# A change to a kernel

A Trainium2 kernel in raw Bass. Each change is traced through the code before it is run; then its result is given, and at the end why.

## The inputs

From the reference program:

~~~python
kernel_name = 'mk_recurrent_d1_jaxref_r4_d7a39b'
~~~

The reference program's inputs, by name, type and shape:

~~~text
L0_attn_hidden_states: float32 [4, 1024, 512]
L0_attn_w_qkvz: float32 [6144, 512]
L0_attn_w_ba: float32 [32, 512]
L0_attn_conv_w: float32 [4096, 4]
L0_attn_dt_bias: float32 [16]
L0_attn_A_log: float32 [16]
L0_attn_norm_weight: float32 [128]
L0_attn_w_out: float32 [512, 2048]
L0_ffn_w_router: float32 [512]
L0_ffn_b_router: float32 []
L0_ffn_norm1_w: float32 [512]
L0_ffn_wv: float32 [512, 512]
L0_ffn_bv: float32 [512]
L0_ffn_wo: float32 [512, 512]
L0_ffn_norm2_w: float32 [512]
L0_ffn_w_gate: float32 [512, 1408]
L0_ffn_w_up: float32 [512, 1408]
L0_ffn_w_down: float32 [1408, 512]
~~~

## The kernel

This version passes the check below. Parts that the changes do not touch are left out, as marked.

~~~python
from contextlib import ExitStack
import numpy as np
import concourse.bass as bass
from concourse import mybir
ALU = mybir.AluOpType
ACT = mybir.ActivationFunctionType
F32 = mybir.dt.float32
F16 = mybir.dt.float16
P = 128
BATCH, T, D = 4, 1024, 512
KT = D // P
FF = 1408
FT = FF // P
NUM_K, NUM_V, TAPS = 8, 16, 4
REP = NUM_V // NUM_K
GROUPS = 2
GK, GV = NUM_K // GROUPS, NUM_V // GROUPS
ROWS_K = 2 * P + 2 * REP * P
GROWS = GK * ROWS_K
HALO = TAPS - 1
PADT = T + HALO
TILE = 256
# ... lines 23 to 29 stand in the diff
BODY_TILES = T // TILE
BODY_CHUNKS = BODY_TILES * CPT
UNITS = BODY_CHUNKS * NB
LEVELS = 7
HALVES = 2
HALF = HEADS // HALVES
PIPE = 3
# ... lines 37 to 39 left out
RMS_EPS = 1e-6
L2_EPS = 1e-6
SCALE = float(P) ** -0.5
C_ID, C_GT, C_ONE, C_LE = range(4)
# ... lines 44 to 46 left out
def constants():
    r = np.arange(P)
    c, m = np.zeros((P, N_CONST, P), np.float32), np.zeros((P, N_MASK, P), np.float16)
    c[:, C_ID] = m[:, M_ID] = np.eye(P)
# ... lines 51 to 53 left out
    c[:, C_ONE] = 1.0
    for i in range(KPB):
        m[:, M_LT + i] = SCALED * (r[:, None] < r[None, :])
        m[:, M_LE + i] = r[:, None] <= r[None, :]
    for lv in range(LEVELS):
        s = 1 << lv
        a, b = r[:, None] // s, r[None, :] // s
        off = (a // 2 == b // 2) & (a % 2 == 1) & (b % 2 == 0)
# ... lines 62 to 150 stand in the diff
            for j in range(NJ):
                dve.wait_ge(s["stat"], NJ * u + j + 1)
                dve.bn_aggr(mv[:, j, :], stats[:, j, :]).then_inc(s["mvs"], 1)
# ... lines 154 to 282 stand in the diff
                i = pe.matmul(bank[2 + f % 2][:], wg_sb[:, k, f * P:(f + 1) * P], h2t[:, u % 2, k, :], start=(k == 0), stop=(k == KT - 1))
            i.then_inc(s["g_ps"], 1)
            if n >= 2:
                pe.wait_ge(s["hid_sb"], n - 1 if f >= 2 else FT * u)
            for k in range(KT):
                i = pe.matmul(bank[4 + f % 2][:], wu_sb[:, k, f * P:(f + 1) * P], h2t[:, u % 2, k, :], start=(k == 0), stop=(k == KT - 1))
            i.then_inc(s["u_ps"], 1)
        def act_gate(act, u, f):
            n = FT * u + f
            act.wait_ge(s["g_ps"], n + 1)
            if f >= 2:
# ... lines 294 to 301 stand in the diff
            dve.wait_ge(s["u_ps"], n + 1)
            dve.wait_ge(s["g_act"], n + 1)
            if u and f == 0:
# ... lines 305 to 441 stand in the diff
    while len(order) < sum(map(len, streams)):
        could = []
        for i, stream in enumerate(streams):
            if at[i] < len(stream):
                after = needs(stream[at[i]])
                if all(a in end for a in after):
                    engine = length(stream[at[i]])[0][0]
                    could.append((max([free.get(engine, 0.0), behind[i]] + [end[a] for a in after]), i))
        first = min(could)[0]
        when, i = min((c for c in could if c[0] <= first + slack), key=lambda c: c[1])
        step = streams[i][at[i]]
# ... lines 453 to 458 left out
        at[i] += 1
        order.append(step)
    return order
def merged(*lists):
    at = [((i + 0.5) / len(steps), n, step) for n, steps in enumerate(lists) for i, step in enumerate(steps)]
    return [step for _, _, step in sorted(at, key=lambda x: x[:2])]
def attention(nc, bank, x, cst, masks, w_qkvz, w_ba, conv_w, dt_bias, a_log, norm_weight, w_out, xt_d, g_d, part_d, out):
    with ExitStack() as ctx:
        def sb(name, shape, dtype=F32):
            return ctx.enter_context(nc.sbuf_tensor(name, shape, dtype))
        def sem(name):
            return ctx.enter_context(nc.semaphore(name))
        con, mask = sb("con", [P, N_CONST, P]), sb("mask", [P, N_MASK, P], F16)
        ident, le, gt, ones = (con[:, i, :] for i in (C_ID, C_LE, C_GT, C_ONE))
# ... lines 473 to 478 left out
        mhalf = sb("mhalf2", [P, 16])
# ... lines 480 to 509 left out
        c_in, c_set = sem("c_in"), sem("c_set")
# ... lines 511 to 521 left out
        s = {n: sem("a_" + n) for n in names}
        first, last = s[names[0]].num, s[names[-1]].num
        def next_round():
            nc.gpsimd.sem_clear(range(first, last + 1))
            nc.all_engine_barrier()
        with nc.Block() as block:
            @block.sync
            def _(sp):
                sp.dma_start(con[:], cst).then_inc(c_in, 16)
                sp.dma_start(mask[:], masks).then_inc(c_in, 16)
                sp.dma_start(nw[:], norm_weight.rearrange("(p a) -> p a", a=1)).then_inc(c_in, 16)
                sp.wait_ge(c_in, 48)
            @block.vector
            def _(dve):
                dve.memset(mhalf[:], -0.5).then_inc(c_set, 1)
                dve.wait_ge(c_set, 1)
        def load_weights(g):
# ... lines 539 to 542 left out
            with nc.Block() as block:
                @block.sync
                def _(sp):
                    for n, (kind, r) in enumerate(loads):
                        if n >= 2:
                            sp.wait_ge(s["wtr_ps"], last_of[n - 2] + 1)
                        if kind == "in":
                            sp.dma_start(stage[n % 2].rearrange("p (a d) -> p a d", a=2), w_qkvz[bass.ds(g * GROWS + r * 2 * P, 2 * P), :].rearrange("(a p) d -> p a d", p=P)).then_inc(s[f"wrow{n % 2}_in"], 16)
                        elif kind == "out":
                            sp.dma_start(stage[n % 2], w_out[r * P:(r + 1) * P, bass.ds(g * (GV * P), GV * P)]).then_inc(s[f"wrow{n % 2}_in"], 16)
                        else:
                            sp.dma_start(stage[n % 2][0:4 * GK, 0:D], w_ba[bass.ds(g * (4 * GK), 4 * GK), :]).then_inc(s[f"wrow{n % 2}_in"], 16)
                    spans = [(0, GK, NUM_K * P, GK * P), (GK, 2 * GK, 0, GK * P), (2 * GK, 4 * GK, 2 * NUM_K * P, GV * P)]
                    for lo, hi, base, width in spans:
                        sp.dma_start(taps[:, lo:hi, :], conv_w[bass.ds(g * width + base, width), :].rearrange("(h p) t -> p h t", p=P)).then_inc(s["small_in"], 16)
                    sp.dma_start(dtb[:], dt_bias[bass.ds(g * GV, GV)].partition_broadcast(P)).then_inc(s["small_in"], 16)
                    sp.dma_start(neg_a[:], a_log[bass.ds(g * GV, GV)].partition_broadcast(P)).then_inc(s["small_in"], 16)
                    sp.wait_ge(s["small_in"], 80)
                @block.tensor
                def _(pe):
                    for i, (n, kind, r, part) in enumerate(steps):
                        pe.wait_ge(s[f"wrow{n % 2}_in"], 16 * (n // 2 + 1))
                        if i >= 2:
                            pe.wait_ge(s["wtr_sb"], i - 1)
                        rows = 4 * GK if kind == "ba" else P
                        for k in range(4):
                            c = (part * 4 + k) * P
                            t = pe.transpose(bank[i % 2][:, k * P:k * P + rows], stage[n % 2][0:rows, c:c + P], ident[0:rows, 0:rows])
                        t.then_inc(s["wtr_ps"], 1)
                @block.vector
                def _(dve):
                    for i, (n, kind, r, part) in enumerate(steps):
                        dve.wait_ge(s["wtr_ps"], i + 1)
                        src = bank[i % 2][:].rearrange("p (k c) -> p k c", k=4)
                        if kind == "in":
                            dve.tensor_copy(wt[:, :, (2 * r + part) * P:(2 * r + part + 1) * P], src).then_inc(s["wtr_sb"], 1)
                        elif kind == "out":
                            dve.tensor_copy(wot[:, part * 4:part * 4 + 4, r * P:(r + 1) * P], src).then_inc(s["wtr_sb"], 1)
                        else:
                            dve.tensor_copy(wba[:], src[:, :, 0:4 * GK]).then_inc(s["wtr_sb"], 1)
                    dve.wait_ge(s["nega"], 1)
                    dve.tensor_scalar(neg_a[:], neg_a[:], -1.0, None, ALU.mult).then_inc(s["nega"], 1)
                @block.scalar
                def _(act):
                    act.wait_ge(s["small_in"], 80)
                    act.activation(neg_a[:], neg_a[:], ACT.Exp).then_inc(s["nega"], 1)
# ... lines 589 to 612 left out
        fills = [step for step in tile_steps if step[0] in ("sums", "keys", "keys back", "values") or step[0] == "product" and step[2] == 0]
# ... lines 614 to 634 left out
        def pe_product(pe, q, par, i, k):
            kind, h = prods[i]
            n = q * NP + i
            if k == 0:
                if i == 0:
                    pe.wait_ge(s[f"x_in{par}"], 16 * (q // 2 + 1))
# ... lines 641 to 654 left out
        def act_product(act, q, par, i):
# ... lines 656 to 658 left out
            if kind in "kqv":
# ... lines 660 to 662 left out
                act.activation(raw[:, f % 2, :], b_p[:, 0:WIN], ACT.Copy).then_inc(s["pj_sb"], 1)
# ... lines 664 to 668 left out
            else:
                act.activation(ba[:, h].rearrange("p k s r -> p (k s r)"), b_p[:, 0:4 * GK], ACT.Copy).then_inc(s["pj_sb"], 1)
        def dve_conv(dve, q, par, i, tap):
            kind, h = feats[i]
            n = q * NF + i
            acc, src = feature(par, kind, h), raw[:, i % 2, tap:tap + TILE]
# ... lines 675 to 699 left out
            pool.tensor_tensor(sq[:], a, a, ALU.mult).then_inc(s["sq_sb"], 1)
# ... lines 701 to 708 left out
            b_tr = tile_bank("sums", j)
# ... lines 710 to 860 left out
        def act_gate(act, c):
            act.wait_ge(s["gc_ps"], c + 1)
            if c >= 2:
                act.wait_ge(s["s_sb"], NB * (c - 1))
                act.wait_ge(s["gs_sb"], 3 * (c - 1))
            act.activation(gex[:, c % 2].rearrange("p a h -> p (a h)"), b_a[:, 0:3 * GV], ACT.Exp).then_inc(s["gc_sb"], 1)
# ... lines 867 to 973 left out
        def each_head(pe, dst, lhsT, rhs, done=None, start=True, stop=True):
# ... lines 975 to 1069 left out
                dve.wait_ge(s["v_sb"], tile * UPT)
# ... lines 1071 to 1141 left out
        def act_squares(act, n):
            act.wait_ge(s["xf_sb"], n + 1)
            if n:
                act.wait_ge(s["rm1_sb"], n)
                act.wait_ge(s["sn_sb"], n)
            for h in range(HEADS):
                i = act.activation(osq[:, h], tq[:, n % 2, h], ACT.Square, accum_out=ssq[:, h:h + 1])
            i.then_inc(s["sn_sb"], 1)
        def pool_rms(pool, n):
            pool.wait_ge(s["sn_sb"], n + 1)
            if n:
                pool.wait_ge(s["xn_sb"], n)
            pool.tensor_scalar(rms[:], ssq[:], 1.0 / P, RMS_EPS, ALU.mult, ALU.add).then_inc(s["rm1_sb"], 1)
            pool.wait_ge(s["rm1_sb"], n + 1)
            pool.tensor_tensor(rms[:], rms[:], mhalf[:, 0:HEADS], ALU.pow).then_inc(s["rm_sb"], 1)
            pool.wait_ge(s["rm_sb"], n + 1)
            pool.tensor_tensor(tq[:, n % 2], tq[:, n % 2], rms[:].unsqueeze(2).broadcast_to([P, HEADS, P]), ALU.mult).then_inc(s["xn_sb"], 1)
# ... lines 1159 to 1289 left out
        order = scheduled([*streams["halves"], streams["tiles"], streams["build"], streams["core"], streams["out"]], length, needs,
                          loose=("tile", "out", "kend", "recall", "query", "eps", "learn", "answer"))
        with nc.Fori(0, GROUPS) as g:
            load_weights(g)
            with nc.Block() as block:
                @block.sync
                def _(sp):
                    load_tile(sp, 0, 0, 0)
                @block.tensor
                def _(pe):
                    for step in tile_steps:
                        pe_tile(pe, 0, 0, step)
                @block.scalar
                def _(act):
                    for step in tile_steps:
                        act_tile(act, 0, 0, step)
                @block.vector
                def _(dve):
                    for step in tile_steps:
                        dve_tile(dve, 0, 0, step)
                @block.gpsimd
                def _(pool):
                    for step in tile_steps:
                        pool_tile(pool, 0, 0, step)
            next_round()
            with nc.Fori(0, BATCH) as b:
                row = b * T
                with nc.Block() as block:
                    @block.sync
                    def _(sp):
                        def load(q):
                            load_tile(sp, q, (q + 1) % 2, b * PADT + ((q + 1) * TILE if q + 1 < BODY_TILES else PADT))
                        load(0)
                        load(1)
                        for c in range(BODY_CHUNKS):
# ... lines 1325 to 1328 left out
                            for dst, src in ((prow, part_d), (grow, g_d), (xrow, x)):
                                sp.dma_start(dst[:], src[bass.ds(row + c * P, P), :]).then_inc(s["rows_in"], 16)
# ... lines 1331 to 1337 left out
                    def _(pe):
# ... lines 1339 to 1374 left out
                    def _(act):
# ... lines 1376 to 1401 left out
                    def _(dve):
# ... lines 1403 to 1427 left out
                    @block.gpsimd
                    def _(pool):
                        for kind, *i in order:
# ... lines 1431 to 1437 left out
                                pool_kend(pool, *i)
                            elif kind == "gated":
                                pool_gate_out(pool, *i)
                            elif kind == "norm":
                                pool_rms(pool, *i)
                            elif kind == "out":
                                if i[1] == GV - 1:
# ... lines 1445 to 1457 stand in the diff
def kernel(**inputs):
    import concourse.bacc as bacc
    from concourse.bass_utils import run_bass_kernel_spmd
    nc = bacc.Bacc("TRN2", target_bir_lowering=False, num_devices=1)
    arrays, args = {}, []
    def give(name, a):
        a = np.ascontiguousarray(a)
        arrays[name] = a
        args.append(nc.dram_tensor(name, a.shape, mybir.dt.from_np(a.dtype), kind="ExternalInput").ap())
    give("x", np.asarray(inputs["L0_attn_hidden_states"]).reshape(BATCH * T, D))
    for name, a in zip(("cst", "masks"), constants()):
        give(name, a)
    for name in _INS:
        give(name, np.asarray(inputs["L0_attn_" + name]))
    for name in _FFN:
        a = np.asarray(inputs["L0_ffn_" + name])
        if name == "b_router":
# ... lines 1475 to 1480 stand in the diff
    r = run_bass_kernel_spmd(nc, [arrays], core_ids=[0])
    return r.results[0]["out"].reshape(BATCH, T, D)
~~~

## The check

Each version is built for the chip and then run in the instruction-level simulator with its race detector on. The run must end, and the outputs must be finite and agree with the reference within bounds. A version can fail by a data race, a semaphore race, a deadlock, NaN or inf, wrong values, a read of memory that it has not written, or a refusal by the build. The simulator fills memory that was never written with NaN and refuses most reads of bytes that still belong to an earlier tile. The race detector takes semaphore waits and drains, with what follows from them, as order. Queue order serves between TensorE's matmuls and transposes, except in the row-tile case below; on another engine it does not order a compute instruction's write after an earlier compute instruction's read, whatever the distance. It also counts as data races, when nothing orders them, two engines on one PSUM bank and 32-partition quadrant, reads included; two matmuls from different row tiles of one tiling mode into one bank and quadrant; and two Pool instructions in which different Q7 cores both read or both write the same 16 partitions, the cores being counted from each operand's start partition. A wait on an engine's compute instruction covers its earlier compute instructions. Most reads of SBUF or PSUM bytes last written under another tensor's name are refused, padding included.

## Change 1, to the kernel above

~~~diff
--- before.py
+++ after.py
@@ -23,7 +23,7 @@
 CPT = TILE // P
 WIN = TILE + HALO
 FTILE = 512
-RUN_TILES = 4
+UNITS_F = BATCH * T // FTILE
 HEADS = 4
 KPB = HEADS // REP
 NB = GV // HEADS
@@ -62,89 +62,101 @@
         m[:, M_L + lv] = (np.eye(P) - off) / SCALED
     m[:, M_L0T] = m[:, M_L].T
     return c, m
-def feed_forward(nc, bank, x, cst, w_router, b_router, norm1_w, wv, bv, wo, norm2_w, w_gate, w_up, w_down, xt_d, g_d, part_d):
+def feed_forward(nc, bank, x, cst, w_router, b_router, norm1_w, wvt, bv, wo, norm2_w, w_gate, w_up, w_down, xt_d, g_d, part_d):
     with ExitStack() as ctx:
         def sb(name, shape, dtype=F32):
             return ctx.enter_context(nc.sbuf_tensor(name, shape, dtype))
         def sem(name):
             return ctx.enter_context(nc.semaphore(name))
         NJ = FTILE // P
-        BUFS = 3
-        ident = sb("f_ident", [P, P])
-        ones = sb("f_ones", [P, P])
-        wv_sb, wo_sb = sb("wv_sb", [P, KT, D]), sb("wo_sb", [P, KT, D])
+        ident, zero = sb("f_ident", [P, P]), sb("f_zero", [P, D])
+        wvt_sb, wo_sb, bvb = sb("wvt_sb", [P, KT, D]), sb("wo_sb", [P, KT, D]), sb("bvb", [P, KT, P])
+        wvo, cbias = sb("wvo", [P, KT, D]), sb("cbias", [P, D])
         wg_sb, wu_sb = sb("wg_sb", [P, KT, FF]), sb("wu_sb", [P, KT, FF])
         wd_sb = sb("wd_sb", [P, FT, D])
         wr_sb, br_sb = sb("wr_sb", [P, D]), sb("br_sb", [P, 1])
         n1_sb, n2_sb, bv_sb = sb("n1_sb", [P, KT]), sb("n2_sb", [P, KT]), sb("bv_sb", [P, KT])
-        eps_sb, mhalf = sb("eps_sb", [P, 1]), sb("mhalf", [P, NJ])
-        xn = sb("xn", [P, BUFS, NJ, D])
-        junk, junk2 = sb("junk", [P, D], F16), sb("junk2", [P, D], F16)
+        mhalf = sb("mhalf", [P, NJ])
+        xn, h = sb("xn", [P, 2, NJ, D]), sb("h", [P, 2, NJ, D])
+        junk, junk2, junk3 = (sb(n, [P, D], F16) for n in ("junk", "junk2", "junk3"))
         stats, mv = sb("stats", [P, NJ, 6]), sb("mv", [P, NJ, 2])
         rstd, ssq, r1 = sb("rstd", [P, NJ]), sb("ssq", [P, NJ]), sb("r1", [P, NJ])
-        score, routed, kept = sb("score", [P, NJ]), sb("routed", [P, BUFS, NJ]), sb("kept", [P, BUFS, NJ])
-        h1 = sb("h1", [P, 2, D])
-        xt, h1t = sb("xt", [P, KT, FTILE]), sb("h1t", [P, KT, FTILE])
-        vt = sb("vt", [P, KT, FTILE])
-        hsq = vt
-        ht, h2t = sb("ht", [P, 2, KT, FTILE]), sb("h2t", [P, 2, KT, FTILE])
-        r2, r2diag = sb("r2", [P, NJ]), sb("r2diag", [P, NJ, P])
+        score, routed, kept = sb("score", [P, NJ]), sb("routed", [P, 2, NJ]), sb("kept", [P, 2, NJ])
+        xt = sb("xt", [P, 2, KT, FTILE])
+        ssh, r2 = sb("ssh", [P, NJ]), sb("r2", [P, NJ])
+        h2 = sb("h2", [P, 2, D])
+        h2t = sb("h2t", [P, 2, KT, FTILE])
         gate = sb("gate", [P, 2, FTILE])
-        zero = gate[:, 0]
         hid = sb("hid", [P, FT, FTILE])
         sel = sb("sel", [P, 2, D])
-        w_in, w_late, z_set, z_out = (sem(n) for n in ("w_in", "w_late", "z_set", "z_out"))
-        names = ["x_in", "stat", "mvs", "var", "rst", "xnd", "sqd", "scr", "r1a", "r1d", "rtd", "kpt", "h1d", "trx", "trh", "xtd", "h1td",
-                 "xt_out", "v_ps", "v_sb", "a_ps", "h_sb", "sq_sb", "ss_ps", "ms_sb", "r2_sb", "r2diag", "r2_ps", "h2_sb", "g_ps", "u_ps", "g_act",
-                 "hid_sb", "d_ps", "xk", "selw", "g_done", "g_out0", "g_out1"]
+        names = ["c_in", "r_in", "w_in", "g_in", "d_in", "z_set", "z_out", "h_set", "bvb", "wvo_ps", "wvo_sb", "cb_ps", "cb_sb",
+                 "x_in0", "x_in1", "x_in2", "x_in3", "stat", "mvs", "var", "rst", "xnd", "sqd", "scr", "r1a", "r1d", "rtd", "kpt", "xc",
+                 "trx", "xtd", "xt_out", "a_ps", "h_sb", "sq_sb", "r2a", "r2d", "h2s", "trh", "h2td", "xk", "hk",
+                 "g_ps", "u_ps", "g_act", "hid_sb", "d_ps", "selw", "g_done", "g_out0", "g_out1"]
         s = {n: sem("f_" + n) for n in names}
         first, last = s[names[0]].num, s[names[-1]].num
         kp = lambda a: a.rearrange("(k p) n -> p k n", p=P)
         tail = xt_d.shape[2] - BATCH * PADT
         zeros = [(xt_d[:, :, b * PADT:b * PADT + HALO], zero[:, 0:KT * HALO].rearrange("p (k c) -> p k c", k=KT)) for b in range(BATCH)]
         zeros += [(xt_d[:, k, BATCH * PADT:], zero[:, 0:tail]) for k in range(KT)]
-        zeros += [(part_d.rearrange("(r p) d -> p r d", p=P), zero.unsqueeze(1).broadcast_to([P, BATCH * T // P, D]))]
-        late = [(wg_sb[:], kp(w_gate)), (wu_sb[:], kp(w_up)), (wd_sb[:], kp(w_down))]
-        early = [(ident[:], cst[:, C_ID, :]), (ones[:], cst[:, C_ONE, :]), (wv_sb[:], kp(wv)), (wo_sb[:], kp(wo)),
-                 (wr_sb[:], w_router.partition_broadcast(P)), (br_sb[:], b_router.partition_broadcast(P)),
-                 (n1_sb[:], norm1_w), (n2_sb[:], norm2_w), (bv_sb[:], bv)]
-        with nc.Block() as block:
-            @block.sync
-            def _(sp):
-                for dst, src in early:
-                    sp.dma_start(dst, src).then_inc(w_in, 16)
-                sp.wait_ge(w_in, 16 * len(early))
-            @block.scalar
-            def _(act):
-                act.wait_ge(w_in, 16 * len(early))
-                for dst, src in late:
-                    act.dma_start(dst, src).then_inc(w_late, 16)
-                act.wait_ge(z_set, 1)
-                for dst, src in zeros:
-                    act.dma_start(dst, src).then_inc(z_out, 16)
-            @block.gpsimd
-            def _(pool):
-                pool.memset(zero, 0.0).then_inc(z_set, 1)
-                pool.memset(eps_sb[:], RMS_EPS)
-                pool.memset(mhalf[:], -0.5)
+        zeros += [(part_d.rearrange("(r p) d -> p r d", p=P), zero[:].unsqueeze(1).broadcast_to([P, BATCH * T // P, D]))]
+        small = [(n1_sb[:], norm1_w), (n2_sb[:], norm2_w), (bv_sb[:], bv)]
+        route = [(wr_sb[:], w_router.partition_broadcast(P)), (br_sb[:], b_router.partition_broadcast(P))]
+        def pe_merge_weights(pe):
+            pe.wait_ge(s["w_in"], 32)
+            for k in range(KT):
+                for e in range(KT):
+                    i = pe.matmul(bank[2 + k][:], wvt_sb[:, e, k * P:(k + 1) * P], wo_sb[:, e, :], start=(e == 0), stop=(e == KT - 1))
+                i.then_inc(s["wvo_ps"], 1)
+            pe.wait_ge(s["bvb"], 1)
+            for e in range(KT):
+                i = pe.matmul(bank[6][:], bvb[:, e, :], wo_sb[:, e, :], start=(e == 0), stop=(e == KT - 1))
+            i.then_inc(s["cb_ps"], 1)
+        def act_merge_weights(act):
+            act.wait_ge(s["c_in"], 16 * (1 + len(small)))
+            for k in range(KT):
+                act.wait_ge(s["wvo_ps"], k + 1)
+                act.activation(wvo[:, k, :], bank[2 + k][:], ACT.Identity, scale=n1_sb[:, k:k + 1]).then_inc(s["wvo_sb"], 1)
+        def dve_spread_bias(dve):
+            dve.wait_ge(s["c_in"], 16 * (1 + len(small)))
+            dve.tensor_copy(bvb[:], bv_sb[:].unsqueeze(2).broadcast_to([P, KT, P])).then_inc(s["bvb"], 1)
+        def dve_bias(dve):
+            dve.wait_ge(s["cb_ps"], 1)
+            dve.tensor_copy(cbias[:], bank[6][:]).then_inc(s["cb_sb"], 1)
         def pool_layernorm(pool, u):
             pool.wait_ge(s["mvs"], NJ * (u + 1))
+            if u:
+                pool.wait_ge(s["xnd"], NJ * u)
             pool.tensor_scalar(rstd[:], mv[:, :, 1], LN_EPS, None, ALU.add).then_inc(s["var"], 1)
             pool.wait_ge(s["var"], u + 1)
             pool.tensor_tensor(rstd[:], rstd[:], mhalf[:], ALU.pow).then_inc(s["rst"], 1)
             pool.wait_ge(s["sqd"], NJ * (u + 1))
             if u:
-                pool.wait_ge(s["h1d"], NJ * u)
+                pool.wait_ge(s["h_sb"], NJ * u)
             pool.tensor_scalar(r1[:], ssq[:], 1.0 / D, RMS_EPS, ALU.mult, ALU.add).then_inc(s["r1a"], 1)
             pool.wait_ge(s["r1a"], u + 1)
             pool.tensor_tensor(r1[:], r1[:], mhalf[:], ALU.pow).then_inc(s["r1d"], 1)
-        def pool_rms(pool, u):
-            pool.wait_ge(s["ms_sb"], u + 1)
-            pool.tensor_tensor(r2[:], r2[:], mhalf[:], ALU.pow).then_inc(s["r2_sb"], 1)
+        def pool_offset(pool, u, j):
+            pool.wait_ge(s["xnd"], NJ * u + j + 1)
+            if u == 0 and j == 0:
+                pool.wait_ge(s["cb_sb"], 1)
+            if u >= 2:
+                pool.wait_ge(s["selw"], NJ * (u - 2) + j + 1)
+            pool.tensor_tensor(h[:, u % 2, j, :], xn[:, u % 2, j, :], cbias[:], ALU.add).then_inc(s["xc"], 1)
+        def pool_rms(pool, u, j):
+            n = NJ * u + j
+            pool.wait_ge(s["sq_sb"], n + 1)
+            if u:
+                pool.wait_ge(s["h2s"], n - NJ + 1)
+            pool.tensor_scalar(r2[:, j:j + 1], ssh[:, j:j + 1], 1.0 / D, RMS_EPS, ALU.mult, ALU.add).then_inc(s["r2a"], 1)
+            pool.wait_ge(s["r2a"], n + 1)
+            pool.tensor_tensor(r2[:, j:j + 1], r2[:, j:j + 1], mhalf[:, 0:1], ALU.pow).then_inc(s["r2d"], 1)
         def dve_stats(dve, u):
-            dve.wait_ge(s["x_in"], 16 * (u + 1))
             for j in range(NJ):
-                dve.bn_stats(stats[:, j, :], xn[:, u % BUFS, j, :]).then_inc(s["stat"], 1)
+                dve.wait_ge(s[f"x_in{j}"], 16 * (u + 1))
+                if u:
+                    dve.wait_ge(s["mvs"], NJ * (u - 1) + j + 1)
+                dve.bn_stats(stats[:, j, :], xn[:, u % 2, j, :]).then_inc(s["stat"], 1)
             if u:
                 dve.wait_ge(s["xnd"], NJ * u)
                 dve.wait_ge(s["var"], u)
@@ -154,129 +166,109 @@
         def dve_normalise(dve, u):
             dve.wait_ge(s["rst"], u + 1)
             for j in range(NJ):
-                rows = xn[:, u % BUFS, j, :]
+                rows = xn[:, u % 2, j, :]
                 dve.tensor_scalar(rows, rows, mv[:, j, 0:1], rstd[:, j:j + 1], ALU.subtract, ALU.mult).then_inc(s["xnd"], 1)
         def dve_router(dve, u):
+            if u == 0:
+                dve.wait_ge(s["r_in"], 16 * len(route))
             for j in range(NJ):
-                n, rows = NJ * u + j, xn[:, u % BUFS, j, :]
+                n, rows = NJ * u + j, xn[:, u % 2, j, :]
                 dve.wait_ge(s["xnd"], n + 1)
                 if n:
                     dve.wait_ge(s["sqd"], n)
                     dve.wait_ge(s["scr"], n)
                 if u and j == 0:
                     dve.wait_ge(s["r1a"], u)
+                    dve.wait_ge(s["rtd"], u)
                 dve.tensor_tensor_reduce(junk[:], rows, rows, 1.0, 0.0, ALU.mult, ALU.add, ssq[:, j:j + 1]).then_inc(s["sqd"], 1)
                 dve.tensor_tensor_reduce(junk2[:], rows, wr_sb[:], 1.0, 0.0, ALU.mult, ALU.add, score[:, j:j + 1]).then_inc(s["scr"], 1)
             dve.wait_ge(s["scr"], NJ * (u + 1))
-            dve.tensor_scalar(routed[:, u % BUFS], score[:], br_sb[:, 0:1], 0.0, ALU.add, ALU.is_gt).then_inc(s["rtd"], 1)
+            if u >= 2:
+                dve.wait_ge(s["selw"], NJ * (u - 1))
+            dve.tensor_scalar(routed[:, u % 2], score[:], br_sb[:, 0:1], 0.0, ALU.add, ALU.is_gt).then_inc(s["rtd"], 1)
             dve.wait_ge(s["rtd"], u + 1)
-            dve.tensor_scalar(kept[:, u % BUFS], routed[:, u % BUFS], -1.0, 1.0, ALU.mult, ALU.add).then_inc(s["kpt"], 1)
+            dve.tensor_scalar(kept[:, u % 2], routed[:, u % 2], -1.0, 1.0, ALU.mult, ALU.add).then_inc(s["kpt"], 1)
         def pe_columns(pe, u, j):
             n = NJ * u + j
+            if n == 0:
+                pe.wait_ge(s["c_in"], 16 * (1 + len(small)))
             pe.wait_ge(s["xnd"], n + 1)
             if n:
                 pe.wait_ge(s["xtd"], n)
-            if u and j == 0:
-                pe.wait_ge(s["h_sb"], KT * u)
             for k in range(KT):
-                i = pe.transpose(bank[0][:, k * P:(k + 1) * P], xn[:, u % BUFS, j, k * P:(k + 1) * P], ident[:])
+                i = pe.transpose(bank[0][:, k * P:(k + 1) * P], xn[:, u % 2, j, k * P:(k + 1) * P], ident[:])
             i.then_inc(s["trx"], 1)
-            pe.wait_ge(s["h1d"], n + 1)
-            if n:
-                pe.wait_ge(s["h1td"], n)
+        def act_columns(act, u, j):
+            if u >= 2 and j == 0:
+                act.wait_ge(s["a_ps"], NJ * (u - 1))
+                act.wait_ge(s["xt_out"], 16 * (u - 1))
+            act.wait_ge(s["trx"], NJ * u + j + 1)
+            act.activation(xt[:, u % 2, :, j * P:(j + 1) * P], bank[0][:].rearrange("p (k c) -> p k c", k=KT), ACT.Copy).then_inc(s["xtd"], 1)
+        def pe_attn(pe, u, j):
+            n = NJ * u + j
+            pe.wait_ge(s["xtd"], n + 1)
+            if n == 0:
+                pe.wait_ge(s["wvo_sb"], KT)
+                pe.wait_ge(s["cb_sb"], 1)
+            if n >= 2:
+                pe.wait_ge(s["h_sb"], n - 1)
+            if u >= 2 and j == 0:
+                pe.wait_ge(s["selw"], NJ * (u - 1))
             for k in range(KT):
-                i = pe.transpose(bank[1][:, k * P:(k + 1) * P], h1[:, j % 2, k * P:(k + 1) * P], ident[:])
-            i.then_inc(s["trh"], 1)
-        def act_columns(act, u, j):
-            if u and j == 0:
-                act.wait_ge(s["h_sb"], KT * u)
-                act.wait_ge(s["xt_out"], 16 * u)
-            act.wait_ge(s["trx"], NJ * u + j + 1)
-            act.activation(xt[:, :, j * P:(j + 1) * P], bank[0][:].rearrange("p (k c) -> p k c", k=KT), ACT.Copy).then_inc(s["xtd"], 1)
-        def dve_norm1(dve, u, j):
+                i = pe.matmul(bank[6 + j % 2][:], xt[:, u % 2, k, j * P:(j + 1) * P], wvo[:, k, :], start=(k == 0), stop=(k == KT - 1))
+            i.then_inc(s["a_ps"], 1)
+        def dve_attn(dve, u, j):
             n = NJ * u + j
             dve.wait_ge(s["r1d"], u + 1)
+            dve.wait_ge(s["xc"], n + 1)
+            dve.wait_ge(s["a_ps"], n + 1)
+            rows = h[:, u % 2, j, :]
+            dve.scalar_tensor_tensor(out=rows, in0=bank[6 + j % 2][:], scalar=r1[:, j:j + 1], in1=rows, op0=ALU.mult, op1=ALU.add).then_inc(s["h_sb"], 1)
+        def act_squares(act, u, j):
+            n = NJ * u + j
+            act.wait_ge(s["h_sb"], n + 1)
+            if n:
+                act.wait_ge(s["sq_sb"], n)
+            if u:
+                act.wait_ge(s["r2a"], n - NJ + 1)
+            act.activation(junk3[:], h[:, u % 2, j, :], ACT.Square, accum_out=ssh[:, j:j + 1]).then_inc(s["sq_sb"], 1)
+        def dve_norm2(dve, u, j):
+            n = NJ * u + j
+            dve.wait_ge(s["r2d"], n + 1)
             if n >= 2:
                 dve.wait_ge(s["trh"], n - 1)
-            dve.tensor_scalar(h1[:, j % 2], xn[:, u % BUFS, j, :], r1[:, j:j + 1], None, ALU.mult).then_inc(s["h1d"], 1)
-        def dve_columns(dve, u, j):
-            dve.wait_ge(s["trh"], NJ * u + j + 1)
-            if u and j == 0:
-                dve.wait_ge(s["v_ps"], KT * u)
-            dve.tensor_tensor(h1t[:, :, j * P:(j + 1) * P], bank[1][:].rearrange("p (k c) -> p k c", k=KT),
-                              n1_sb[:].unsqueeze(2).broadcast_to([P, KT, P]), ALU.mult).then_inc(s["h1td"], 1)
-        def pe_value(pe, u, e):
-            if e == 0:
-                pe.wait_ge(s["h1td"], NJ * (u + 1))
-                pe.wait_ge(s["xtd"], NJ * (u + 1))
-            elif e >= 2:
-                pe.wait_ge(s["v_sb"], KT * u + e - 1)
+            dve.tensor_scalar(h2[:, j % 2, :], h[:, u % 2, j, :], r2[:, j:j + 1], None, ALU.mult).then_inc(s["h2s"], 1)
+        def pe_back(pe, u, j):
+            n = NJ * u + j
+            pe.wait_ge(s["h2s"], n + 1)
+            if n:
+                pe.wait_ge(s["h2td"], n)
             for k in range(KT):
-                i = pe.matmul(bank[e % 2][:], wv_sb[:, k, e * P:(e + 1) * P], h1t[:, k, :], start=(k == 0), stop=(k == KT - 1))
-            i.then_inc(s["v_ps"], 1)
-        def act_value(act, u, e):
-            if u and e == 0:
-                act.wait_ge(s["ss_ps"], u)
-            act.wait_ge(s["v_ps"], KT * u + e + 1)
-            act.activation(vt[:, e, :], bank[e % 2][:], ACT.Identity, bias=bv_sb[:, e:e + 1]).then_inc(s["v_sb"], 1)
-        def pe_attn(pe, u, c):
-            if c == 0:
-                pe.wait_ge(s["v_sb"], KT * (u + 1))
-            elif c >= 2:
-                pe.wait_ge(s["h_sb"], KT * u + c - 1)
-            for k in range(KT):
-                i = pe.matmul(bank[c % 2][:], wo_sb[:, k, c * P:(c + 1) * P], vt[:, k, :], start=(k == 0), stop=(k == KT - 1))
-            i.then_inc(s["a_ps"], 1)
-        def dve_attn(dve, u, c):
-            if c == 0:
-                dve.wait_ge(s["xtd"], NJ * (u + 1))
-                if u > 1:
-                    dve.wait_ge(s["d_ps"], NJ * (u - 1))
-            dve.wait_ge(s["a_ps"], KT * u + c + 1)
-            dve.tensor_tensor(ht[:, u % 2, c, :], bank[c % 2][:], xt[:, c, :], ALU.add).then_inc(s["h_sb"], 1)
-        def act_squares(act, u):
-            act.wait_ge(s["a_ps"], KT * (u + 1))
-            for k in range(KT):
-                act.wait_ge(s["h_sb"], KT * u + k + 1)
-                act.activation(hsq[:, k, :], ht[:, u % 2, k, :], ACT.Square).then_inc(s["sq_sb"], 1)
-        def pe_sums(pe, u):
-            pe.wait_ge(s["sq_sb"], KT * (u + 1))
-            if u > 1:
-                pe.wait_ge(s["selw"], NJ * (u - 1))
-            for j in range(NJ):
-                for k in range(KT):
-                    i = pe.matmul(bank[7][:, j:j + 1], hsq[:, k, j * P:(j + 1) * P], ones[:, 0:1], start=(k == 0), stop=(k == KT - 1))
-            i.then_inc(s["ss_ps"], 1)
-        def act_sums(act, u):
-            act.wait_ge(s["ss_ps"], u + 1)
-            if u:
-                act.wait_ge(s["r2diag"], NJ * u)
-            act.activation(r2[:], bank[7][:, 0:NJ], ACT.Identity, scale=1.0 / D, bias=eps_sb[:, 0:1]).then_inc(s["ms_sb"], 1)
-        def dve_diagonal(dve, u):
-            dve.wait_ge(s["r2_sb"], u + 1)
-            if u:
-                dve.wait_ge(s["r2_ps"], u)
-            for j in range(NJ):
-                dve.tensor_scalar(r2diag[:, j], ident[:], r2[:, j:j + 1], None, ALU.mult).then_inc(s["r2diag"], 1)
-        def pe_factors(pe, u):
-            pe.wait_ge(s["ms_sb"], u + 1)
-            for j in range(NJ):
-                pe.wait_ge(s["r2diag"], NJ * u + j + 1)
-                i = pe.matmul(bank[7][:, j * P:(j + 1) * P], ones[:], r2diag[:, j], start=True, stop=True)
-            i.then_inc(s["r2_ps"], 1)
-        def dve_norm2(dve, u):
-            dve.wait_ge(s["r2_ps"], u + 1)
-            if u > 1:
+                i = pe.transpose(bank[1][:, k * P:(k + 1) * P], h2[:, j % 2, k * P:(k + 1) * P], ident[:])
+            i.then_inc(s["trh"], 1)
+        def dve_back(dve, u, j):
+            n = NJ * u + j
+            dve.wait_ge(s["trh"], n + 1)
+            if u >= 2 and j == 0:
                 dve.wait_ge(s["u_ps"], FT * (u - 1))
-            for k in range(KT):
-                dve.scalar_tensor_tensor(out=h2t[:, u % 2, k, :], in0=ht[:, u % 2, k, :], scalar=n2_sb[:, k:k + 1], in1=bank[7][:],
-                                         op0=ALU.mult, op1=ALU.mult).then_inc(s["h2_sb"], 1)
+            dve.tensor_tensor(h2t[:, u % 2, :, j * P:(j + 1) * P], bank[1][:].rearrange("p (k c) -> p k c", k=KT),
+                              n2_sb[:].unsqueeze(2).broadcast_to([P, KT, P]), ALU.mult).then_inc(s["h2td"], 1)
+        def dve_keep(dve, u, j):
+            n = NJ * u + j
+            rows, keep = xn[:, u % 2, j, :], h[:, u % 2, j, :]
+            dve.wait_ge(s["kpt"], u + 1)
+            dve.wait_ge(s["xc"], n + 1)
+            dve.wait_ge(s["trx"], n + 1)
+            dve.tensor_scalar(rows, rows, kept[:, u % 2, j:j + 1], None, ALU.mult).then_inc(s["xk"], 1)
+            dve.wait_ge(s["xk"], n + 1)
+            dve.wait_ge(s["h2s"], n + 1)
+            dve.scalar_tensor_tensor(out=keep, in0=keep, scalar=routed[:, u % 2, j:j + 1], in1=rows, op0=ALU.mult, op1=ALU.add).then_inc(s["hk"], 1)
         def pe_gate_up(pe, u, f):
             n = FT * u + f
             if f == 0:
-                pe.wait_ge(s["h2_sb"], KT * (u + 1))
+                pe.wait_ge(s["h2td"], NJ * (u + 1))
             if n == 0:
-                pe.wait_ge(w_late, 16 * len(late))
+                pe.wait_ge(s["g_in"], 32)
             if n >= 2:
                 pe.wait_ge(s["g_act"], n - 1)
             for k in range(KT):
@@ -294,8 +286,6 @@
                 act.wait_ge(s["hid_sb"], n - 1)
             elif u:
                 act.wait_ge(s["hid_sb"], FT * u)
-            else:
-                act.wait_ge(z_out, 16 * len(zeros))
             act.activation(gate[:, f % 2, :], bank[2 + f % 2][:], ACT.Silu).then_inc(s["g_act"], 1)
         def dve_hidden(dve, u, f):
             n = FT * u + f
@@ -305,137 +295,150 @@
                 dve.wait_ge(s["d_ps"], NJ * u)
             dve.tensor_tensor(hid[:, f, :], bank[4 + f % 2][:], gate[:, f % 2, :], ALU.mult).then_inc(s["hid_sb"], 1)
         def pe_down(pe, u, j):
-            n, out = NJ * u + j, bank[6 + j % 2]
+            n = NJ * u + j
+            if n == 0:
+                pe.wait_ge(s["d_in"], 16)
             if n >= 2:
                 pe.wait_ge(s["selw"], n - 1)
-            if j == 1:
-                pe.wait_ge(s["h2_sb"], KT * min(u + 2, RUN_TILES))
-            for k in range(KT):
-                pe.matmul(out[:, k * P:(k + 1) * P], ht[:, u % 2, k, j * P:(j + 1) * P], ident[:], start=(k == 0), stop=False, skip_group_check=True)
-            pe.wait_ge(s["hid_sb"], FT * (u + 1))
+            if j == 0:
+                pe.wait_ge(s["h_sb"], NJ * min(u + 2, UNITS_F))
+                pe.wait_ge(s["hid_sb"], FT * (u + 1))
             for f in range(FT):
-                i = pe.matmul(out[:], hid[:, f, j * P:(j + 1) * P], wd_sb[:, f, :], start=False, stop=(f == FT - 1), skip_group_check=True)
+                i = pe.matmul(bank[6 + j % 2][:], hid[:, f, j * P:(j + 1) * P], wd_sb[:, f, :], start=(f == 0), stop=(f == FT - 1))
             i.then_inc(s["d_ps"], 1)
         def dve_select(dve, u, j):
             n = NJ * u + j
             if n >= 2:
                 dve.wait_ge(s[f"g_out{j % 2}"], 16 * (n // 2))
-            dve.wait_ge(s["kpt"], u + 1)
-            dve.tensor_scalar(sel[:, j % 2, :], xn[:, u % BUFS, j, :], kept[:, u % BUFS, j:j + 1], None, ALU.mult).then_inc(s["xk"], 1)
-            dve.wait_ge(s["xk"], n + 1)
+            dve.wait_ge(s["hk"], n + 1)
             dve.wait_ge(s["d_ps"], n + 1)
-            dve.scalar_tensor_tensor(out=sel[:, j % 2, :], in0=bank[6 + j % 2][:], scalar=routed[:, u % BUFS, j:j + 1], in1=sel[:, j % 2, :],
+            dve.scalar_tensor_tensor(out=sel[:, j % 2, :], in0=bank[6 + j % 2][:], scalar=routed[:, u % 2, j:j + 1], in1=h[:, u % 2, j, :],
                                      op0=ALU.mult, op1=ALU.add).then_inc(s["selw"], 1)
         def act_select(act, u, j):
             act.wait_ge(s["selw"], NJ * u + j + 1)
             act.activation(sel[:, j % 2, :], sel[:, j % 2, :], ACT.Silu).then_inc(s["g_done"], 1)
-        columns = [("norm1", 0)] + [step for j in range(NJ) for step in ([("norm1", j + 1)] if j + 1 < NJ else []) + [("columns", j)]]
-        first_half = (columns + [("value", e) for e in range(KT)] + [("attn", c) for c in range(KT)]
-                      + [("sums",), ("factors",), ("norm2",)])
+        front = [("columns", 0), ("columns", 1), ("attn", 0), ("columns", 2), ("attn", 1), ("columns", 3), ("back", 0), ("attn", 2), ("back", 1), ("attn", 3),
+                 ("back", 2), ("back", 3)]
         order = [(step, 0) for step in (("stats",), ("normalise",), ("router",))]
-        for u in range(RUN_TILES + 1):
+        for u in range(UNITS_F + 1):
             lists = []
-            if u < RUN_TILES:
-                lists.append([(step, u) for step in first_half])
+            if u < UNITS_F:
+                lists.append([(step, u) for step in front])
             if u:
                 lists.append([(("gate", f), u - 1) for f in range(FT)])
             order += merged(*lists)
             lists = []
             if u:
                 lists.append([(("down", j), u - 1) for j in range(NJ)])
-            if u + 1 < RUN_TILES:
+            if u + 1 < UNITS_F:
                 lists.append([(step, u + 1) for step in (("stats",), ("normalise",), ("router",))])
             order += merged(*lists)
-        with nc.Fori(0, BATCH * T // (RUN_TILES * FTILE)) as run:
-            row = run * (RUN_TILES * FTILE)
-            column = run * (RUN_TILES * FTILE // T * PADT)
-            with nc.Block() as block:
-                @block.sync
-                def _(sp):
-                    def load(u):
-                        sp.dma_start(xn[:, u % BUFS], x[bass.ds(row + u * FTILE, FTILE), :].rearrange("(j p) d -> p j d", p=P)).then_inc(s["x_in"], 16)
-                    load(0)
-                    for u in range(RUN_TILES + 1):
-                        if u + 1 < RUN_TILES:
-                            if u >= 2:
-                                sp.wait_ge(s["xk"], NJ * (u - 1))
-                                sp.wait_ge(s["h1d"], NJ * (u - 1))
-                            sp.wait_ge(s["x_in"], 16 * (u + 1))
-                            load(u + 1)
-                        if u < RUN_TILES:
-                            sp.wait_ge(s["xtd"], NJ * (u + 1))
-                            at = u * FTILE // T * PADT + HALO + u * FTILE % T
-                            sp.dma_start(xt_d[:, :, bass.ds(column + at, FTILE)], xt[:]).then_inc(s["xt_out"], 16)
-                        if u:
-                            for j in range(NJ):
-                                sp.wait_ge(s["g_done"], NJ * (u - 1) + j + 1)
-                                sp.dma_start(g_d[bass.ds(row + (u - 1) * FTILE + j * P, P), :], sel[:, j % 2, :]).then_inc(s[f"g_out{j % 2}"], 16)
-                    sp.wait_ge(s["xt_out"], 16 * RUN_TILES)
-                    for p in range(2):
-                        sp.wait_ge(s[f"g_out{p}"], 8 * NJ * RUN_TILES)
-                @block.gpsimd
-                def _(pool):
-                    pool_layernorm(pool, 0)
-                    for u in range(RUN_TILES):
-                        pool_rms(pool, u)
-                        if u + 1 < RUN_TILES:
-                            pool_layernorm(pool, u + 1)
-                @block.vector
-                def _(dve):
-                    for (kind, *i), u in order:
-                        if kind == "stats":
-                            dve_stats(dve, u)
-                        elif kind == "normalise":
-                            dve_normalise(dve, u)
-                        elif kind == "router":
-                            dve_router(dve, u)
-                        elif kind == "norm1":
-                            dve_norm1(dve, u, *i)
-                        elif kind == "columns":
-                            dve_columns(dve, u, *i)
-                        elif kind == "attn":
-                            dve_attn(dve, u, *i)
-                        elif kind == "factors":
-                            dve_diagonal(dve, u)
-                        elif kind == "norm2":
-                            dve_norm2(dve, u)
-                        elif kind == "gate":
-                            dve_hidden(dve, u, *i)
-                        elif kind == "down":
-                            dve_select(dve, u, *i)
-                @block.scalar
-                def _(act):
-                    for (kind, *i), u in order:
-                        if kind == "columns":
-                            act_columns(act, u, *i)
-                        elif kind == "value":
-                            act_value(act, u, *i)
-                        elif kind == "sums":
-                            act_squares(act, u)
-                            act_sums(act, u)
-                        elif kind == "gate":
-                            act_gate(act, u, *i)
-                        elif kind == "down":
-                            act_select(act, u, *i)
-                @block.tensor
-                def _(pe):
-                    for (kind, *i), u in order:
-                        if kind == "columns":
-                            pe_columns(pe, u, *i)
-                        elif kind == "value":
-                            pe_value(pe, u, *i)
-                        elif kind == "attn":
-                            pe_attn(pe, u, *i)
-                        elif kind == "sums":
-                            pe_sums(pe, u)
-                        elif kind == "factors":
-                            pe_factors(pe, u)
-                        elif kind == "gate":
-                            pe_gate_up(pe, u, *i)
-                        elif kind == "down":
-                            pe_down(pe, u, *i)
-            nc.gpsimd.sem_clear(range(first, last + 1))
-            nc.all_engine_barrier()
+        with nc.Block() as block:
+            @block.sync
+            def _(sp):
+                def load(u):
+                    for j in range(NJ):
+                        sp.dma_start(xn[:, u % 2, j, :], x[u * FTILE + j * P:u * FTILE + (j + 1) * P, :]).then_inc(s[f"x_in{j}"], 16)
+                def columns_out(u):
+                    sp.wait_ge(s["xtd"], NJ * (u + 1))
+                    at = u * FTILE // T * PADT + HALO + u * FTILE % T
+                    sp.dma_start(xt_d[:, :, at:at + FTILE], xt[:, u % 2]).then_inc(s["xt_out"], 16)
+                load(0)
+                sp.dma_start(ident[:], cst[:, C_ID, :]).then_inc(s["c_in"], 16)
+                for dst, src in small:
+                    sp.dma_start(dst, src).then_inc(s["c_in"], 16)
+                for dst, src in route:
+                    sp.dma_start(dst, src).then_inc(s["r_in"], 16)
+                sp.dma_start(wvt_sb[:], kp(wvt)).then_inc(s["w_in"], 16)
+                sp.dma_start(wo_sb[:], kp(wo)).then_inc(s["w_in"], 16)
+                sp.wait_ge(s["w_in"], 32)
+                sp.dma_start(wg_sb[:], kp(w_gate)).then_inc(s["g_in"], 16)
+                sp.dma_start(wu_sb[:], kp(w_up)).then_inc(s["g_in"], 16)
+                load(1)
+                sp.wait_ge(s["g_in"], 32)
+                sp.dma_start(wd_sb[:], kp(w_down)).then_inc(s["d_in"], 16)
+                columns_out(0)
+                sp.wait_ge(s["d_in"], 16)
+                sp.wait_ge(s["z_set"], 1)
+                for dst, src in zeros:
+                    sp.dma_start(dst, src).then_inc(s["z_out"], 16)
+                for u in range(1, UNITS_F + 1):
+                    if u < UNITS_F:
+                        columns_out(u)
+                    if u + 1 < UNITS_F:
+                        sp.wait_ge(s["hk"], NJ * u)
+                        load(u + 1)
+                    for j in range(NJ):
+                        sp.wait_ge(s["g_done"], NJ * (u - 1) + j + 1)
+                        row = (u - 1) * FTILE + j * P
+                        sp.dma_start(g_d[row:row + P, :], sel[:, j % 2, :]).then_inc(s[f"g_out{j % 2}"], 16)
+                sp.wait_ge(s["z_out"], 16 * len(zeros))
+                sp.wait_ge(s["xt_out"], 16 * UNITS_F)
+                for p in range(2):
+                    sp.wait_ge(s[f"g_out{p}"], 8 * NJ * UNITS_F)
+            @block.gpsimd
+            def _(pool):
+                pool.memset(mhalf[:], -0.5).then_inc(s["h_set"], 1)
+                pool.memset(zero[:], 0.0).then_inc(s["z_set"], 1)
+                pool.wait_ge(s["h_set"], 1)
+                pool_layernorm(pool, 0)
+                for u in range(UNITS_F):
+                    for j in range(NJ):
+                        pool_offset(pool, u, j)
+                    for j in range(NJ):
+                        pool_rms(pool, u, j)
+                    if u + 1 < UNITS_F:
+                        pool_layernorm(pool, u + 1)
+            @block.vector
+            def _(dve):
+                dve_spread_bias(dve)
+                for (kind, *i), u in order:
+                    if kind == "stats":
+                        dve_stats(dve, u)
+                    elif kind == "normalise":
+                        dve_normalise(dve, u)
+                    elif kind == "router":
+                        dve_router(dve, u)
+                        if u == 0:
+                            dve_bias(dve)
+                    elif kind == "attn":
+                        dve_attn(dve, u, *i)
+                    elif kind == "back":
+                        dve_norm2(dve, u, *i)
+                        dve_back(dve, u, *i)
+                        dve_keep(dve, u, *i)
+                    elif kind == "gate":
+                        dve_hidden(dve, u, *i)
+                    elif kind == "down":
+                        dve_select(dve, u, *i)
+            @block.scalar
+            def _(act):
+                act_merge_weights(act)
+                for (kind, *i), u in order:
+                    if kind == "columns":
+                        act_columns(act, u, *i)
+                    elif kind == "attn":
+                        act_squares(act, u, *i)
+                    elif kind == "gate":
+                        act_gate(act, u, *i)
+                    elif kind == "down":
+                        act_select(act, u, *i)
+            @block.tensor
+            def _(pe):
+                pe_merge_weights(pe)
+                for (kind, *i), u in order:
+                    if kind == "columns":
+                        pe_columns(pe, u, *i)
+                    elif kind == "attn":
+                        pe_attn(pe, u, *i)
+                    elif kind == "back":
+                        pe_back(pe, u, *i)
+                    elif kind == "gate":
+                        pe_gate_up(pe, u, *i)
+                    elif kind == "down":
+                        pe_down(pe, u, *i)
+        nc.gpsimd.sem_clear(range(first, last + 1))
+        nc.all_engine_barrier()
 def scheduled(streams, length, needs, loose, slack=SLACK):
     free, end, order = {}, {}, []
     at, behind = [0] * len(streams), [0.0] * len(streams)
@@ -1445,13 +1448,13 @@
                                     pool_out(pool, i[0])
                 next_round()
 def program(nc, x, cst, masks, w_qkvz, w_ba, conv_w, dt_bias, a_log, norm_weight, w_out,
-            w_router, b_router, norm1_w, wv, bv, wo, norm2_w, w_gate, w_up, w_down, out):
+            w_router, b_router, norm1_w, wvt, bv, wo, norm2_w, w_gate, w_up, w_down, out):
     xt_d = nc.dram_tensor("xt_scratch", (P, KT, BATCH * PADT + WIN), F32, kind="Internal").ap()
     g_d = nc.dram_tensor("g_scratch", (BATCH * T, D), F32, kind="Internal").ap()
     part_d = nc.dram_tensor("part_scratch", (BATCH * T, D), F32, kind="Internal").ap()
     with ExitStack() as ctx:
         bank = [ctx.enter_context(nc.psum_tensor(f"bank{i}", [P, 512], F32)) for i in range(8)]
-        feed_forward(nc, bank, x, cst, w_router, b_router, norm1_w, wv, bv, wo, norm2_w, w_gate, w_up, w_down, xt_d, g_d, part_d)
+        feed_forward(nc, bank, x, cst, w_router, b_router, norm1_w, wvt, bv, wo, norm2_w, w_gate, w_up, w_down, xt_d, g_d, part_d)
         attention(nc, bank, x, cst, masks, w_qkvz, w_ba, conv_w, dt_bias, a_log, norm_weight, w_out, xt_d, g_d, part_d, out)
 _INS = ["w_qkvz", "w_ba", "conv_w", "dt_bias", "A_log", "norm_weight", "w_out"]
 _FFN = ["w_router", "b_router", "norm1_w", "wv", "bv", "wo", "norm2_w", "w_gate", "w_up", "w_down"]
@@ -1475,6 +1478,8 @@
             a = a.reshape(1)
         elif name in ("norm1_w", "norm2_w", "bv"):
             a = a.reshape(KT, P).T
+        elif name == "wv":
+            a = a.T
         give(name, a)
     args.append(nc.dram_tensor("out", (BATCH * T, D), F32, kind="ExternalOutput").ap())
     program(nc, *args)
~~~

### Trace

1. The diff, hunk by hunk.
- `RUN_TILES` becomes `UNITS_F = BATCH * T // FTILE` = 8. The feed-forward is unrolled over 8 units instead of a two-trip `Fori`.
- Buffers: `xn` has 2 slots, and `h`, `wvt_sb`, `wvo`, `bvb`, `cbias`, `zero`, `h2` and `junk3` are new. `xt` gets 2 slots. `h1`, `h1t`, `vt`, `ht` and the `r2diag` path are gone.
- Semaphores: `x_in0`..`x_in3`, `c_in`, `r_in`, `w_in`, `g_in`, `d_in`, `xc`, `hk` and others; 51 names.
- `pe_merge_weights` uses banks 2..6. Columns use bank 0, back uses bank 1, attn and down use banks 6/7, gate and up use 2..5.
- The sync queue loads one row block per `j`, writes `xt` out, and issues the zeros. Waits of sync on `x_in` are gone.
- The host passes `wv` transposed.

2. Space per partition. The large tensors are `ident` 512, `zero` 2048, `wvt_sb` + `wo_sb` 16384, `bvb` 2048, `wvo` 8192, `cbias` 2048, three FFN weights 67584, `wr_sb` 2048, `xn` + `h` 32768, junks 3072, `xt` 16384, `h2` 4096, `h2t` 16384, `gate` 4096, `hid` 22528 and `sel` 4096. They total 204288 bytes. Small tensors add about 0.4 KiB before padding. The Trainium skill's SBUF page gives about 208 KiB usable = 212992, so it fits with roughly 8 KiB left.

3. Algebra. `wvt_sb[:, e, k*P:(k+1)*P]` as lhsT with `wo_sb[:, e, :]` gives rows k of wv·wo. The scale `n1_sb[:, k:k+1]` is per partition of that row block. `r1` per token is applied after the product, which is legal because it is a row factor. `bvb` repeats bv along 128 columns, so bank 6 holds bv·wo on every partition. The end value is `kept*xn + routed*h + routed*down`, as before. Values agree.

4. Startup order. PE waits `w_in` 32, merges, then waits `bvb`, which DVE gives after `c_in` 64. ACT takes `wvo_ps` 1..4. DVE reaches `dve_bias` after router 0. Pool's `pool_offset(0,0)` waits `cb_sb` 1. Does any of these wait on a later step? `pool_layernorm(0)` needs `sqd` 4, which router 0 gives without the pool's `r1`. No cycle.

5. Steady state, u = 2. `pe_attn(2,0)` waits `selw` 4, given by down of unit 0, which the order places in round 1. `pe_down(1,0)` waits `h_sb` 12, given by front 2, earlier in the order. Sync in trip 1: `columns_out(1)` at `xtd` 8, `load(2)` at `hk` 4, then the four g writes. `act_columns(2,0)` needs `xt_out` 16, already issued. `dve_select(1,0)`, n = 4, needs `g_out0` 32, from n = 0 and 2, issued in trip 1. Last trip u = 8: no load or columns, only g writes. The final waits are `z_out` 144, `xt_out` 128 and `g_out` 256, which equal the increments. No deadlock.

6. Reuse of memory. `load(u+1)` waits `hk` 4u; `dve_keep` waited `xc` and `trx` before rewriting `xn`, so Pool, PE and DVE have finished with it. `h` is rewritten by `pool_offset` after `selw` of u-2. `h2` slot: `trh` n-1. `h2t`: `u_ps` 11(u-1). `r2`: `h2s` n-3. `ssh`: `r2a` n-3. `mv`: `xnd` and `var`. `score`: `rtd`. `routed` and `kept`: `selw` 4(u-1). Each closes.

7. Banks. Bank 6 of the bias is read by `dve_bias` and `pe_attn` n = 0 waits `cb_sb`. Banks 2..5 are read by ACT before `wvo_sb` 4, which PE waits before the first gate. Banks 6/7 pass between attn and down through `selw` and `h_sb`. Banks 0 and 1 wait `xtd` n and `h2td` n. No pair of engines is left on one bank.

8. Input semaphores. `load(0)` issues `.then_inc(s[f"x_in{j}"], 16)` for j = 0..3. Sync then issues the constants and weights, waits `w_in` 32, issues wg and wu, and issues `load(1)`, which increments the same `x_in0`..`x_in3` by 16. DVE in `dve_stats(0)` waits `x_in0` ≥ 16 before `bn_stats` on slot 0. Is `load(1)` ordered after completion of `load(0)`, or after DVE's wait? `w_in` counts only the `wvt` and `wo` transfers. The Trainium skill's DMA page says completion is not FIFO per issuing engine, and that a wait can pass early when two DMAs in flight share one semaphore, because the later one's engine completions fill the count. Nothing from DVE precedes `load(1)`: no wait on `stat`, `xnd` or `x_in0`. The removed line `sp.wait_ge(s["x_in"], 16 * (u + 1))` was that order. So 16 on `x_in0` can be made of increments of both transfers. The suspicion stands.

9. Later loads. `load(2)` follows `columns_out(1)`, whose `xtd` 8 implies stats 1 and `x_in{j}` 32. Both earlier transfers are complete there, so only the first pair is affected.

10. `xt_out`. `columns_out(0)` increments it, and `columns_out(1)` follows once `xtd` is 8. Between them sync waits `d_in`, `z_set` and no `xt_out`. `act_columns(2,0)` waits `xt_out` ≥ 16 to overwrite slot 0. `act_columns(1, ...)` has no `xt_out` wait because of `if u >= 2`. Both transfers can be in flight, so the 16 may again be a mixture; the same recurs at u = 3 with 32, and on. The old single slot waited `16 * u` and left only one in flight. This is a second fault of the same kind, and it also leaves the read of `xt` slot 0 unproven against ACT's write.

11. Other shared counts. `c_in` 64, `r_in` 32, `w_in` 32 and `g_in` 32 are waited only at their totals. `g_out0` and `g_out1`: the DMA of n is issued after `g_done` of n, which follows `dve_select`'s wait on the DMA of n-2, so one per semaphore is in flight. These close.

12. Weighing. Values, space, banks and progress hold. Two counts are shared by transfers that nothing orders: `x_in{j}` between `load(0)` and `load(1)`, met first, and `xt_out` from unit 2 on. Both lack the ordering wait whatever the timing; in practice the early load may well have finished, which leaves some room for a pass if only actual overlap is judged. The forecast is a semaphore race, first at the `x_in` waits of unit 0, or else at `xt_out`.

Verdict before the run: it fails with a semaphore race (chance of passing: 22 in 100).

### Result

The version deadlocked.

~~~text
DeadlockException: Deadlock detected!
simulate(): machine quiescent with 44 timeline(s) still parked — deadlock:
  core 0 I-100: parked on SemWait { wait: SyncWait { sync_type: semaphore, id: 148, ant_name: Some("f_g_done"), wait_mode: sem_ge_imm, wait_value: Some(4), wait_reg: None }, receive_overhead_ns: 0 }
  core 0 I-1958: parked on SemWait { wait: SyncWait { sync_type: semaphore, id: 147, ant_name: Some("f_selw"), wait_mode: sem_ge_imm, wait_value: Some(4), wait_reg: None }, receive_overhead_ns: 8 }
  core 0 I-2745: parked on SemWait { wait: SyncWait { sync_type: semaphore, id: 130, ant_name: Some("f_xtd"), wait_mode: sem_ge_imm, wait_value: Some(9), wait_reg: None }, receive_overhead_ns: 29 }
[cut]
~~~

## Trying a fix

The message, cut after three waits, has sync at `f_g_done` 4, a second instruction at `f_selw` 4 and a third at `f_xtd` 9. By the code these are the g write of n = 3, `act_select(0, 3)` and `pe_columns(2, 1)`. In round 1 `merged` yields down 0, stats, down 1, normalise, down 2, router, down 3. DVE thus meets `dve_router(2)`, whose added `dve.wait_ge(s["selw"], NJ * (u - 1))` asks for 4, before `dve_select(0, 3)`, which gives the fourth. The wait protects `routed` and `kept`, now two slots, so it stays here; with two slots the write of `routed` has to follow the last select. One ordering edit supplies that, without a third slot. The counts that steps 8 and 10 found unordered, `x_in{j}` and `xt_out`, would remain, so sync gets those waits too.

~~~diff
--- before.py
+++ after.py
@@ -332,6 +332,8 @@
                 lists.append([(("down", j), u - 1) for j in range(NJ)])
             if u + 1 < UNITS_F:
-                lists.append([(step, u + 1) for step in (("stats",), ("normalise",), ("router",))])
+                lists.append([(step, u + 1) for step in (("stats",), ("normalise",))])
             order += merged(*lists)
+            if u + 1 < UNITS_F:
+                order.append((("router",), u + 1))
         with nc.Block() as block:
             @block.sync
@@ -343,4 +345,6 @@
                     sp.wait_ge(s["xtd"], NJ * (u + 1))
                     at = u * FTILE // T * PADT + HALO + u * FTILE % T
+                    if u:
+                        sp.wait_ge(s["xt_out"], 16 * u)
                     sp.dma_start(xt_d[:, :, at:at + FTILE], xt[:, u % 2]).then_inc(s["xt_out"], 16)
                 load(0)
@@ -355,4 +359,6 @@
                 sp.dma_start(wg_sb[:], kp(w_gate)).then_inc(s["g_in"], 16)
                 sp.dma_start(wu_sb[:], kp(w_up)).then_inc(s["g_in"], 16)
+                for j in range(NJ):
+                    sp.wait_ge(s[f"x_in{j}"], 16)
                 load(1)
                 sp.wait_ge(s["g_in"], 32)
~~~

All four selects of unit u - 1 now precede `dve_router(u + 1)`, so its `selw` count comes from earlier DVE steps. Normalise needs only the first half of `pool_layernorm`, so no new cycle appears. The sync waits ask for transfers already issued and leave one counted transfer in flight on each shared semaphore. Space is unchanged. The main risk is a race in units 2 to 7, which the deadlock kept from running, or in the left-out attention lines. Chance of passing: 80 in 100.

The patched version passed the check.

The pass confirms the patch as a whole, which was not run on a chip; no hunk ran alone. The router move cures the deadlock but puts the whole router behind the last select. A third slot for `routed` and `kept`, with its wait one unit further back, would let the router stay where it was. The sync waits on `x_in{j}` add order that is not needed. The wait on `xt_out` is not needed to protect the slots of `xt`, and orders an increment only for the first pair of transfers. The first try's "`act_select(0, 3)`" is one of three candidates for I-1958, beside `dve_router(2)` and `pool_offset(2, 3)`. "one counted transfer in flight on each shared semaphore" fails for `c_in`, `r_in`, `w_in`, `g_in` and `z_out`, which are waited only at their totals.

## Why change 1 failed

The deciding rule comes from the code: one engine runs its instructions in `order`, so a wait for an increment that the same engine makes later can never be met. Before the change `routed` and `kept` had `BUFS` = 3 slots, and `dve_router` had no `selw` wait at all. A chip would hang too: the Trainium skill's hang page names an unsatisfiable set of semaphore waits as a cause. Not run there.

The trace in hindsight. Step 6 stopped short at "`routed` and `kept`: `selw` 4(u-1). Each closes." The wait does protect the slots, but the step asked only whether it protects them, not whether it can be met where it stands. Step 5 declared "No deadlock" after tracing u = 2 for `pe_attn`, but did not visit `dve_router(2)`. Working out the keys of `merged` for lists of four and three steps would have shown the router before down 3. Step 12's "progress hold" repeats the error.

Step 8 also overreaches, and so does step 10 in part; step 9's "only the first pair is affected" and step 12 repeat step 8, and the try followed them. By the Trainium skill's DMA page, an increment lands after every earlier write of its SDMA engine, across queues. These 128-partition transfers use all 16 engines. So `w_in` 32 covers `load(0)` before `load(1)` is issued. For `xt_out`, the slot of `xt` is safe: `dve_select(0, 2)` waits on `g_out0` 16, whose transfer is issued after `columns_out(1)`; `act_columns(2, 0)` comes after `act_select(0, 3)`, which follows that select. Both transfers have therefore ended before ACT's wait. The increments of `columns_out(1)` are, however, ordered neither after those of `columns_out(0)` nor after that wait, so a race report on this count is not ruled out. Each later transfer is issued only after the one before it has ended, so step 10's "the same recurs at u = 3" is false. The patched version adds waits at both places, so its pass does not test them without those waits.

To carry over. When a change adds a wait to a step that is merged with the steps giving the awaited count, write out the merged order for one engine. Check that the last needed increment comes before the wait in that same queue.
